# SBUF layout of an adaLN block kernel: setup and statistics buffers moved to the phase-one scope, and four residual-tile slots in the FFN phase

A Trainium2 kernel in raw Bass, reviewed for correctness before it was run.

## The reference

~~~python
import numpy as np
import jax
import jax.numpy as jnp
def _softmax(x, axis=-1):
    return jax.nn.softmax(x, axis=axis)
def _gelu(x):
    return jax.nn.gelu(x, approximate=True)
def _silu(x):
    return jax.nn.silu(x)
def _sigmoid(x):
    return jax.nn.sigmoid(x)
def _layernorm(x, axis=-1, eps=1e-05):
    m = jnp.mean(x, axis=axis, keepdims=True)
    v = jnp.var(x, axis=axis, keepdims=True)
    return (x - m) / jnp.sqrt(v + eps)
def _scatter_add(tgt, idx, src, axis=0):
    return tgt.at[idx].add(src)
def _segment_sum(src, seg, n):
    return jax.ops.segment_sum(src, seg, n)
kernel_name = 'mk_adaln_d1_jaxref_r4_e0a3e5'
def setup_inputs(seed: int=0):
    np.random.seed(seed)
    _w = jnp.asarray
    def _L0_attn_setup():
        import math
        import jax, jax.numpy as jnp
        import numpy as np
        IN_F, OUT_F, HID = (1024, 1024, 1024)
        WINDOW, STRIPES = (6, 3)
        def make_sparse_mask(n_in=IN_F, n_out=OUT_F, window=WINDOW, stripes=STRIPES):
            m = np.zeros((n_in, n_out), dtype=np.float32)
            stride = int(math.sqrt(n_in))
            for k in range(stripes):
                ps = stride * k
                for i in range(0, n_in, window):
                    m[ps + i:ps + i + window, i:i + window] = 1.0
            mb = m.astype(bool)
            return jnp.asarray((mb | mb.T).astype(np.float32))
        key = jax.random.key(seed)
        k1, k2, k3, k4 = jax.random.split(key, 4)
        scale = 1.0 / math.sqrt(IN_F)
        x = jax.random.normal(k1, (8, 192, IN_F), dtype=jnp.float32)
        w1 = jax.random.normal(k2, (HID, IN_F), dtype=jnp.float32) * scale
        w2 = jax.random.normal(k3, (OUT_F, HID), dtype=jnp.float32) * scale
        b2 = jax.random.normal(k4, (OUT_F,), dtype=jnp.float32) * scale
        return {'x': x, 'w1': w1, 'w2': w2, 'b2': b2, 'sparse_mask': make_sparse_mask()}
    _L0_attn_in = _L0_attn_setup()
    def _L0_ffn_setup():
        import jax, jax.numpy as jnp
        import numpy as np
        HIDDEN = 1024
        INTER = 2752
        RANK = 256
        B, S = (2, 512)
        key = jax.random.key(seed)
        ks = jax.random.split(key, 7)
        sc = 0.02
        return {'x': jax.random.normal(ks[0], (B, S, HIDDEN), dtype=jnp.float32), 'U1': jax.random.normal(ks[1], (HIDDEN, RANK), dtype=jnp.float32) * sc, 'V1': jax.random.normal(ks[2], (RANK, 2 * INTER), dtype=jnp.float32) * sc, 'U2': jax.random.normal(ks[3], (INTER, RANK), dtype=jnp.float32) * sc, 'V2': jax.random.normal(ks[4], (RANK, HIDDEN), dtype=jnp.float32) * sc, 'b1': jax.random.normal(ks[5], (2 * INTER,), dtype=jnp.float32) * sc, 'b2': jax.random.normal(ks[6], (HIDDEN,), dtype=jnp.float32) * sc}
    _L0_ffn_in = _L0_ffn_setup()
    _L0_c = _w((lambda *s: np.random.randn(*s).astype(np.float32) * 0.05)(8, 1024))
    _L0_wmod = _w((lambda *s: np.random.randn(*s).astype(np.float32) * 0.05)(1024, 6 * 1024) * 1024 ** (-0.5))
    _d = {'L0_attn_x': _L0_attn_in['x'], 'L0_attn_w1': _L0_attn_in['w1'], 'L0_attn_w2': _L0_attn_in['w2'], 'L0_attn_b2': _L0_attn_in['b2'], 'L0_attn_sparse_mask': _L0_attn_in['sparse_mask'], 'L0_ffn_U1': _L0_ffn_in['U1'], 'L0_ffn_V1': _L0_ffn_in['V1'], 'L0_ffn_U2': _L0_ffn_in['U2'], 'L0_ffn_V2': _L0_ffn_in['V2'], 'L0_ffn_b1': _L0_ffn_in['b1'], 'L0_ffn_b2': _L0_ffn_in['b2'], 'L0_c': _L0_c, 'L0_wmod': _L0_wmod}
    _x0 = _d['L0_attn_x']
    _d['L0_attn_x'] = jax.random.normal(jax.random.fold_in(jax.random.key(seed), 1), (8, 512, 1024), dtype=_x0.dtype)
    del _x0
    return _d
def reference(L0_attn_x, L0_attn_w1, L0_attn_w2, L0_attn_b2, L0_attn_sparse_mask, L0_ffn_U1, L0_ffn_V1, L0_ffn_U2, L0_ffn_V2, L0_ffn_b1, L0_ffn_b2, L0_c, L0_wmod):
    def _L0_attn_ref(x, w1, w2, b2, sparse_mask):
        import math
        import jax, jax.numpy as jnp
        import numpy as np
        IN_F, OUT_F, HID = (1024, 1024, 1024)
        WINDOW, STRIPES = (6, 3)
        def make_sparse_mask(n_in=IN_F, n_out=OUT_F, window=WINDOW, stripes=STRIPES):
            m = np.zeros((n_in, n_out), dtype=np.float32)
            stride = int(math.sqrt(n_in))
            for k in range(stripes):
                ps = stride * k
                for i in range(0, n_in, window):
                    m[ps + i:ps + i + window, i:i + window] = 1.0
            mb = m.astype(bool)
            return jnp.asarray((mb | mb.T).astype(np.float32))
        attn = jnp.einsum('ds,td->st', w1, w2) * sparse_mask
        y = jnp.einsum('bds,st->bdt', x, attn) + b2
        return jax.nn.gelu(y, approximate=False)
    def _L0_ffn_ref(x, U1, V1, U2, V2, b1, b2):
        import jax, jax.numpy as jnp
        import numpy as np
        HIDDEN = 1024
        INTER = 2752
        RANK = 256
        B, S = (2, 512)
        P = jnp.einsum('bsh,hr->bsr', x, U1)
        H = jnp.einsum('bsr,rf->bsf', P, V1) + b1
        gate, up = (H[..., :INTER], H[..., INTER:])
        act = jax.nn.silu(gate) * up
        Z = jnp.einsum('bsi,ir->bsr', act, U2)
        out = jnp.einsum('bsr,rh->bsh', Z, V2) + b2
        return out
    x = L0_attn_x
    mod = (_silu(L0_c) @ L0_wmod).reshape(L0_c.shape[0], 6, 1, -1)
    sa, ca, ga, sb, cb, gb = (mod[:, 0], mod[:, 1], mod[:, 2], mod[:, 3], mod[:, 4], mod[:, 5])
    ga = (2 * (ga >= 0) - 1) * jnp.maximum(jnp.abs(ga), 0.25)
    gb = (2 * (gb >= 0) - 1) * jnp.maximum(jnp.abs(gb), 0.25)
    h = _layernorm(x, axis=-1) * (1 + ca) + sa
    x = x + ga * _L0_attn_ref(h, L0_attn_w1, L0_attn_w2, L0_attn_b2, L0_attn_sparse_mask)
    h = _layernorm(x, axis=-1) * (1 + cb) + sb
    x = x + gb * _L0_ffn_ref(h, L0_ffn_U1, L0_ffn_V1, L0_ffn_U2, L0_ffn_V2, L0_ffn_b1, L0_ffn_b2)
    return x
_drawn_inputs = setup_inputs
def setup_inputs(seed=0):
    import zlib
    import numpy as np
    out = dict(_drawn_inputs(seed))
    spreads = {}
    factors = {'L0_attn_b2': 8.0,
     'L0_ffn_U1': 8.0,
     'L0_ffn_V1': 8.0,
     'L0_ffn_U2': 8.0,
     'L0_ffn_V2': 8.0,
     'L0_ffn_b1': 26.064,
     'L0_ffn_b2': 64.0}
    for name, (base, spread) in spreads.items():
        noise = np.random.default_rng([zlib.crc32(name.encode()), seed]).standard_normal(out[name].shape)
        drawn = base * np.exp(spread * noise) if base else spread * noise
        out[name] = jnp.asarray(drawn.astype(out[name].dtype))
    for name, factor in factors.items():
        out[name] = (out[name] * factor).astype(out[name].dtype)
    return out
~~~

## The kernel before

This version passed the check below.

Parts that the change does not touch are left out, as marked.

~~~python
from contextlib import ExitStack
import concourse.bass as bass
from concourse import mybir
F32 = mybir.dt.float32
F32R = mybir.dt.float32r
I32 = mybir.dt.int32
ACT = mybir.ActivationFunctionType
ALU = mybir.AluOpType
AX = mybir.AxisListType
P = 128
EPS = 1e-5
GATE_FLOOR = 0.25
def adaln_block(nc, x, w1, w2t, b2, mask, u1, v1, u2, v2, b1_main, b1_tail, b2f, ct, wmod, out):
    NB, TOK, D = x.shape
    FB = D // P
    TT = TOK // P
    R = u1.shape[1]
    RB = R // P
    INTER = u2.shape[0]
    IB = -(-INTER // P)
    HALF = 512
    NH = D // HALF
    width = [min(P, INTER - P * i) for i in range(IB)]
    assert width[-1] == P // 2 and TOK == HALF and IB % 2 == 0 and NB % 2 == 0 and RB == 2
    BAND = 3 * P
    def band_cols(s):
        return max(0, P * (s - 1)), min(D, P * (s + 2))
    off_band = []
    for s in range(FB):
        lo_c, hi_c = band_cols(s)
        for a, e in ((0, lo_c), (hi_c, D)):
            while a < e:
                off_band.append((s, a, min(a + HALF, e)))
                a = min(a + HALF, e)
    SCALE1, BETA1, GA, SCALE2, BETA2 = 0, FB, 2 * FB, 3 * FB, 4 * FB
    NCOL = 4 * FB + RB
    x_tiles = x.rearrange("b (n p) d -> b p n d", p=P)
    out_tiles = out.rearrange("b (n p) d -> b n p d", p=P)
    x2_dram = nc.dram_tensor("x2_dram", [NB, TOK, D], F32, kind="Internal").ap()
    x2_store = x2_dram.rearrange("b (n p) d -> b p n d", p=P)
    x2_tiles = x2_dram.rearrange("b (n p) d -> b n p d", p=P)
    pt_dram = nc.dram_tensor("pt_dram", [NB, P, 2, RB, TOK], F32, kind="Internal").ap()
    gb_dram = nc.dram_tensor("gb_dram", [NB, 1, D], F32, kind="Internal").ap()
    with ExitStack() as ctx:
        def sem(name):
            return ctx.enter_context(nc.semaphore(name))
        def buf(scope, name, shape, dt=F32):
            return scope.enter_context(nc.sbuf_tensor(name, shape, dt))
        bank = ctx.enter_context(nc.psum_tensor("bank", [P, 8, HALF], F32))
        ident = buf(ctx, "ident", [P, P])
        table = buf(ctx, "table", [P, NB, NCOL])
        b1_sb = buf(ctx, "b1_sb", [P, IB, 2])
        b2_sb = buf(ctx, "b2_sb", [P, FB])
        minus_half = buf(ctx, "minus_half", [P, TT])
        tick = buf(ctx, "tick", [P, 1])
        off_any = buf(ctx, "off_any", [P, len(off_band)])
        off_max = buf(ctx, "off_max", [P, 1])
        dense_flag = buf(ctx, "dense_flag", [P, 1])
        c_sb = buf(ctx, "c_sb", [P, FB, NB])
        c_pad = buf(ctx, "c_pad", [P, FB, 32])
        mod_sum = buf(ctx, "mod_sum", [P, 4, NB])
        gate_sign = buf(ctx, "gate_sign", [P, 4, NB])
        gate_size = buf(ctx, "gate_size", [P, 4, NB])
        gate_big = buf(ctx, "gate_big", [P, 4, NB])
        gb_feat = buf(ctx, "gb_feat", [P, FB, NB])
        gb_rows = buf(ctx, "gb_rows", [FB * NB, P])
        bn1 = buf(ctx, "bn1", [P, TT, 2, 6])
        bn2 = buf(ctx, "bn2", [P, TT, 2, 6])
        mv1 = buf(ctx, "mv1", [P, TT, 2])
        mv2 = buf(ctx, "mv2", [P, TT, 2])
        ve1 = buf(ctx, "ve1", [P, TT])
        ve2 = buf(ctx, "ve2", [P, TT])
        rstd1 = buf(ctx, "rstd1", [P, TT])
        rstd2 = buf(ctx, "rstd2", [P, TT])
        now1 = buf(ctx, "now1", [P, FB])
        now_beta = buf(ctx, "now_beta", [P, FB])
        now_ga = buf(ctx, "now_ga", [P, FB])
        now2 = buf(ctx, "now2", [P, FB + RB])
        eps = buf(ctx, "eps", [P, TT])
        p01 = ctx.enter_context(ExitStack())
        attn_hi = buf(p01, "attn_hi", [P, FB, D], F32R)
        with ExitStack() as staging:
            masked = buf(staging, "masked", [P, FB, D])
        off_junk = masked[:, 0, 0:HALF]
        attn_lo = buf(p01, "attn_lo", [P, FB, D], F32R)
        sh = buf(p01, "sh", [P, 2, FB, NB])
        sh_hi = buf(p01, "sh_hi", [P, 2, FB, NB], F32R)
        sh_lo = buf(p01, "sh_lo", [P, 2, FB, NB], F32R)
        with ExitStack() as p0:
            w1_sb = buf(p0, "w1_sb", [P, FB, D])
            w2t_sb = buf(p0, "w2t_sb", [P, FB, D])
            mask_sb = buf(p0, "mask_sb", [P, FB, D])
            wm_sb = buf(p0, "wm_sb", [P, 3, FB, HALF])
        with ExitStack() as p1:
            xs = buf(p1, "xs", [P, TT, D])
            h1_hi = buf(p1, "h1_hi", [P, FB, TOK], F32R)
            h1_lo = buf(p1, "h1_lo", [P, FB, TOK], F32R)
            xr = buf(p1, "xr", [P, TT, D])
            nrm = buf(p1, "nrm", [P, TT, D])
            g = buf(p1, "g", [P, FB, TOK])
            h2_hi = buf(p1, "h2_hi", [P, FB, TOK], F32R)
            h2_lo = buf(p1, "h2_lo", [P, FB, TOK], F32R)
            u1_hi = buf(p1, "u1_hi", [P, FB, R], F32R)
            u1_lo = buf(p1, "u1_lo", [P, FB, R], F32R)
            pt_st = buf(p1, "pt_st", [P, 2, RB, TOK], F32R)
            beta_rows = pt_st[0:NB, 1].bitcast(F32)
            mod_rows = pt_st[:, 0].bitcast(F32)
        p01.close()
        p2 = ctx
        v1_hi = buf(p2, "v1_hi", [P, RB, 2 * INTER], F32R)
        v1_lo = buf(p2, "v1_lo", [P, RB, 2 * INTER], F32R)
        with ExitStack() as p2a:
            raw = buf(p2a, "raw", [P, 3, RB * HALF])
        x2t = buf(p2, "x2t", [P, 2, D])
        ffn = buf(p2, "ffn", [P, 2, HALF])
        pt = buf(p2, "pt", [P, 2, 2, RB, TOK], F32R)
        u2_hi = buf(p2, "u2_hi", [P, IB, R], F32R)
        u2_lo = buf(p2, "u2_lo", [P, IB, R], F32R)
        v2_hi = buf(p2, "v2_hi", [P, RB, D], F32R)
        v2_lo = buf(p2, "v2_lo", [P, RB, D], F32R)
        act = buf(p2, "act", [P, 2, TOK])
        act_hi = buf(p2, "act_hi", [P, 4, TOK], F32R)
        act_lo = buf(p2, "act_lo", [P, 4, TOK], F32R)
        z_hi = buf(p2, "z_hi", [P, RB, TOK], F32R)
        z_lo = buf(p2, "z_lo", [P, RB, TOK], F32R)
        gb_bc = buf(p2, "gb_bc", [P, D])
        b2f_bc = buf(p2, "b2f_bc", [P, D])
        const_in = sem("const_in")
        w_in = [sem(f"w_in{k}") for k in range(FB)]
        mask_in = sem("mask_in")
        wm_in = [sem(f"wm_in{i}") for i in range(4)]
        consts_made = sem("consts_made")
        zero_made = sem("zero_made")
        c_ready = sem("c_ready")
        dve_step = sem("dve_step")
        off_known = sem("off_known")
        flag_known = sem("flag_known")
        attn_mm = sem("attn_mm")
        masked_ready = sem("masked_ready")
        attn_hi_ready = sem("attn_hi_ready")
        attn_lo_ready = sem("attn_lo_ready")
        dn_mm = sem("dn_mm")
        dn_masked = sem("dn_masked")
        dn_hi = sem("dn_hi")
        dn_lo = sem("dn_lo")
        mod_mm = sem("mod_mm")
        mod_rows_ready = sem("mod_rows_ready")
        mod_turned = sem("mod_turned")
        mod_read = sem("mod_read")
        mod_placed = sem("mod_placed")
        sh_hi_ready = sem("sh_hi_ready")
        sh_lo_ready = sem("sh_lo_ready")
        gb_turned = sem("gb_turned")
# ... lines 154 to 182 left out
        gelu_done = sem("gelu_done")
        g_ready = sem("g_ready")
        back_done = sem("back_done")
        x2_ready = sem("x2_ready")
        p_done = sem("p_done")
        pt_hi_ready = sem("pt_hi_ready")
        pt_lo_ready = sem("pt_lo_ready")
        pt_out = sem("pt_out")
        raw_in = [sem(f"raw_in{i}") for i in range(3)]
        w_hi_ready = sem("w_hi_ready")
        w_ready = sem("w_ready")
        pt_in = [sem("pt_in0"), sem("pt_in1")]
        gate_done = sem("gate_done")
        up_done = sem("up_done")
        silu_done = sem("silu_done")
        act_done = sem("act_done")
        act_hi_ready = sem("act_hi_ready")
        act_lo_ready = sem("act_lo_ready")
        z_step = sem("z_step")
        z_hi_ready = sem("z_hi_ready")
        z_lo_ready = sem("z_lo_ready")
        o_mm = sem("o_mm")
        ffn_sum = sem("ffn_sum")
        ffn_ready = sem("ffn_ready")
        out_ready = sem("out_ready")
        b2f_in = sem("b2f_in")
        gb_in = sem("gb_in")
        x2t_in = [sem("x2t_in0"), sem("x2t_in1")]
        out_stored = sem("out_stored")
        NCHUNK = wmod.shape[1] // HALF
        wm_view = wmod.rearrange("(k p) n -> p k n", p=P)
        SA, CA, GA_KIND, SB, CB, GB_KIND = range(6)
        KINDS = [CA, SA, GA_KIND, CB, SB, GB_KIND]
        WM_PLACE = [0, 1, 2, 0, 1, 0, 1, 0, 1, 0, 3, 3]
        def chunk_cols(q):
            return slice(KINDS[q // 2] * D + q % 2 * HALF, KINDS[q // 2] * D + (q % 2 + 1) * HALF)
        late_chunk = xs[:].rearrange("p n d -> p (n d)").rearrange("p (k c) -> p k c", k=FB)
        def wm_chunk(q):
            return late_chunk if WM_PLACE[q] == 3 else wm_sb[:, WM_PLACE[q]]
        def before(q):
            return [c for c in range(q) if WM_PLACE[c] == WM_PLACE[q]]
        BACK_LAG, T1_LAG = 1, 2
        def at_start(b, early=True):
            return isinstance(b, int) and b == 0 and early
        def turn1(b):
            return 0 if isinstance(b, int) and b == 0 else b * 16 - 8
        def turn2(b):
            return b * 16 + (8 if isinstance(b, int) and b == NB - 1 else 16)
        UP = INTER + width[-1]
        GROUPS = [(a, min(a + HALF, INTER)) for a in range(0, INTER, HALF)]
        v1_view = v1.rearrange("(k p) f -> p k f", p=P)
        v2_view = v2.rearrange("(k p) f -> p k f", p=P)
        pieces = []
        piece_of = {}
        for q, (a, e) in enumerate(GROUPS):
            for name, base, at in (("gate", 0, 0), ("up", INTER, UP)):
                whole = (e - a) // P * P
                spans = [(a, e, a)] if name == "gate" or whole == e - a else \
                    [(a, a + whole, a), (a + whole, e, INTER - UP)]
                pieces.append([(v1_view[:, :, base + f:base + l], P, RB, l - f, RB * (f - a),
                                v1_hi[:, :, at + to:at + to + l - f], v1_lo[:, :, at + to:at + to + l - f])
                               for f, l, to in spans])
                piece_of[name, q] = len(pieces)
            full, rest = (e - a) // P, (e - a) % P
            i0 = a // P
            parts = [(u2[a:a + full * P, :].rearrange("(i p) r -> p i r", p=P), P, full, R, 0,
                      u2_hi[:, i0:i0 + full, :], u2_lo[:, i0:i0 + full, :])]
            if rest:
                parts.append((u2[a + full * P:e, :].rearrange("(i p) r -> p i r", i=1), rest, 1, R, full * R,
                              u2_hi[0:rest, i0 + full:i0 + full + 1, :],
                              u2_lo[0:rest, i0 + full:i0 + full + 1, :]))
            pieces.append(parts)
            piece_of["u2", q] = len(pieces)
        for h in range(NH):
            pieces.append([(v2_view[:, :, h * HALF:(h + 1) * HALF], P, RB, HALF, 0,
                            v2_hi[:, :, h * HALF:(h + 1) * HALF], v2_lo[:, :, h * HALF:(h + 1) * HALF])])
        PIECES = len(pieces)
        def raw_part(slot, part):
# ... lines 261 to 264 left out
        for m, parts in enumerate(pieces):
            seen[m % 3] += 16 * len(parts)
            raw_count.append(seen[m % 3])
        BAND_ORDER = [6, 7] + list(range(6))
        block = ctx.enter_context(nc.Block())
        @block.sync
        def _(sp):
            sp.dma_start(c_sb[:], ct.rearrange("(k p) b -> p k b", p=P)).then_inc(const_in, 16)
            sp.dma_start(b2_sb[:], b2[:, :]).then_inc(const_in, 16)
            sp.dma_start(b1_sb[:, 0:IB - 1, :], b1_main[:, :, :]).then_inc(const_in, 16)
            sp.dma_start(b1_sb[0:width[-1], IB - 1:IB, :], b1_tail[:, :, :]).then_inc(const_in, 16)
# ... lines 276 to 286 left out
            sp.wait_ge(mod_mm, 1)
            sp.dma_start(xs[:, 0:TT // 2, :], x_tiles[0, :, 0:TT // 2, :]).then_inc(xs_first, 16)
            sp.dma_start(xs[:, TT // 2:TT, :], x_tiles[0, :, TT // 2:TT, :]).then_inc(xs_in, 16)
            for q in range(2, 4):
                wm_load(q)
# ... lines 292 to 302 left out
            def iteration(b, has_y, has_prev, has_load, chunks=(), weights=False):
                if has_y:
                    if has_prev:
                        sp.wait_ge(x2_out, b * 32)
                    else:
                        sp.wait_ge(u1_ready, 1)
                    for half in range(2):
                        n = slice(half * TT // 2, (half + 1) * TT // 2)
                        sp.dma_start(xr[:, n, :], x_tiles[b, :, n, :]).then_inc(xr_in[half], 16)
                for q in chunks:
                    if q == NCHUNK - 2:
# ... lines 314 to 321 left out
                if has_y:
                    sp.wait_ge(x2_ready, b * 8 + 4)
                    sp.dma_start(x2_store[b, :, 0:TT // 2, :], xr[:, 0:TT // 2, :]).then_inc(x2_out, 16)
                if has_prev:
                    sp.wait_ge(pt_lo_ready, b * 2)
# ... lines 327 to 331 left out
                        raw_load(m)
                if has_y:
                    sp.wait_ge(n2_ready, b * 4 + 4)
                    sp.dma_start(x2_store[b, :, TT // 2:TT, :], xr[:, TT // 2:TT, :]).then_inc(x2_out, 16)
                if weights:
                    for m in range(3, 5):
                        raw_load(m)
            iteration(0, True, False, True, (6, 7))
            with sp.Fori(1, NB - 2) as b:
                iteration(b, True, True, True)
            iteration(NB - 2, True, True, False, (10,))
            iteration(NB - 1, True, True, False, (11,), True)
            sp.wait_ge(pt_lo_ready, 2 * NB)
            sp.dma_start(pt_dram[NB - 1], pt_st[:].bitcast(F32)).then_inc(pt_out, 16)
            sp.wait_ge(gb_ready, 1)
            for k in range(FB):
                sp.dma_start(gb_dram[:, 0, k * P:(k + 1) * P], gb_rows[k * NB:(k + 1) * NB, :]).then_inc(gb_out, 16)
            for m in range(5, PIECES):
                raw_load(m)
                if m == 6:
                    sp.wait_ge(x2_out, 32 * NB)
                    sp.dma_start(pt[:, 1].bitcast(F32), pt_dram[1]).then_inc(pt_in[1], 16)
            sp.wait_ge(pt_out, 16 * NB)
            sp.wait_ge(gb_out, 16 * FB)
            sp.dma_start(b2f_bc[:], b2f[:, :].broadcast_to([P, D])).then_inc(b2f_in, 16)
            sp.wait_ge(w_ready, PIECES)
            def tile_in(b, n):
                sp.dma_start(x2t[:, n % 2, :], x2_tiles[b, n]).then_inc(x2t_in[n % 2], 16)
            def batch(b, q, last):
                if not last and not at_start(b):
                    sp.wait_ge(gate_done, b * IB)
                    sp.dma_start(pt[:, 1 - q].bitcast(F32), pt_dram[b + 1]).then_inc(pt_in[1 - q], 16)
                if not at_start(b):
                    sp.wait_ge(ffn_ready, b * 8)
                sp.dma_start(gb_bc[:], gb_dram[b].broadcast_to([P, D])).then_inc(gb_in, 16)
                for n in range(TT):
                    sp.wait_ge(out_ready, b * 8 + 2 * n + 2)
                    sp.dma_start(out_tiles[b, n], x2t[:, n % 2, :]).then_inc(out_stored, 16)
                    sp.wait_ge(out_stored, b * 64 + 16 * n + 16)
                    if n < 2:
                        tile_in(b, n + 2)
                    elif not last:
                        tile_in(b + 1, n - 2)
            tile_in(0, 0)
            tile_in(0, 1)
            batch(0, 0, False)
            with sp.Fori(1, NB // 2) as i:
                batch(i * 2 - 1, 1, False)
                batch(i * 2, 0, False)
            batch(NB - 1, 1, True)
            sp.wait_ge(out_stored, 64 * NB)
        @block.tensor
        def _(pe):
            def three(acc, s_hi, s_lo, m_hi, m_lo, start, stop):
                nc.tensor.matmul(acc, s_hi, m_hi, start=start, stop=False)
                nc.tensor.matmul(acc, s_hi, m_lo, start=False, stop=False)
                return nc.tensor.matmul(acc, s_lo, m_hi, start=False, stop=stop)
            def attn_product(acc, s, a, e):
                for k in range(FB):
                    last = nc.tensor.matmul(acc, w1_sb[:, k, s * P:(s + 1) * P], w2t_sb[:, k, a:e],
                                            start=(k == 0), stop=(k == FB - 1))
                return last
            for k in range(FB):
                pe.wait_ge(w_in[k], 32)
                for s in BAND_ORDER:
                    a, e = band_cols(s)
                    last = nc.tensor.matmul(bank[:, s, 0:e - a], w1_sb[:, k, s * P:(s + 1) * P], w2t_sb[:, k, a:e],
                                            start=(k == 0), stop=(k == FB - 1))
                    if k == FB - 1:
                        last.then_inc(attn_mm, 1)
            pe.wait_ge(flag_known, 1)
            dense = nc.tensor.value_load(dense_flag[0:1, 0:1].bitcast(I32))
            with nc.tensor.If(dense != 0):
                pe.wait_ge(masked_ready, FB)
                for n, (s, a, e) in enumerate(off_band):
                    if n >= 2:
                        pe.wait_ge(dn_masked, n - 1)
                    attn_product(bank[:, n % 2, 0:e - a], s, a, e).then_inc(dn_mm, 1)
            def mod_product(q, rows_bank):
                pe.wait_ge(wm_in[WM_PLACE[q]], 16 * len(before(q)) + 16)
                if q >= 2:
                    pe.wait_ge(mod_rows_ready, q - 1)
                for k in range(FB):
                    j = k % 4
                    last = nc.tensor.matmul(bank[32 * j:32 * j + 32, rows_bank, :], c_pad[:, k, :],
                                            wm_chunk(q)[:, k, :], start=(k < 4), stop=(k >= 4),
                                            skip_group_check=True)
                last.then_inc(mod_mm, 1)
            def mod_turn(q, turn_bank):
# ... lines 421 to 423 left out
                for j in range(4):
                    cols = slice(j * P, (j + 1) * P)
                    last = nc.tensor.transpose(bank[:, turn_bank, cols], mod_rows[:, q % 2, cols], ident[:])
                last.then_inc(mod_turned, 1)
            def mod_pair(q):
# ... lines 429 to 440 left out
            def turn(number, k):
                if not (isinstance(number, int) and number < 2):
                    pe.wait_ge(lo_ready, number - 1)
                for n in range(TT):
                    last = nc.tensor.transpose(bank[:, 2 + k % 2, n * P:(n + 1) * P],
                                               nrm[:, n, k * P:(k + 1) * P], ident[:])
                last.then_inc(turned, 1)
            pe.wait_ge(n1_ready, 4)
            for k in range(FB):
                turn(k, k)
                if k == 1:
                    mod_product(2, 6)
                elif k == 3:
                    mod_product(3, 7)
                elif k == 5:
                    mod_turn(2, 4)
            mod_turn(3, 5)
# ... lines 458 to 475 left out
            with nc.tensor.If(dense != 0):
                pe.wait_ge(dn_lo, len(off_band))
                for part in by_bank(off_band):
                    attn_shift(*part, False, False)
# ... lines 480 to 532 left out
            def p_product(b, k):
# ... lines 534 to 540 left out
                if k == FB - 1:
                    last.then_inc(p_done, 1)
            def iteration(b, has_y, has_prev, has_next):
                for t in range(FB):
# ... lines 545 to 591 left out
            nc.tensor.transpose(bank[0:FB * NB, 4, 0:P], gb_feat[:].rearrange("p k b -> p (k b)"),
                                ident[:]).then_inc(gb_turned, 1)
            iteration(NB, False, True, False)
            def h_waits(b, q, i):
# ... lines 596 to 599 left out
            def h_part(q, i, acc, name, v_hi, v_lo):
                if i % 4 == 0 or i == IB - 1:
                    pe.wait_ge(w_ready, piece_of[name, i // 4])
                for r in range(RB):
                    last = three(acc, v_hi[:, r], v_lo[:, r], pt[:, q, 0, r, :], pt[:, q, 1, r, :],
# ... lines 605 to 621 left out
            def z_product(b, q, i):
                pe.wait_ge(act_lo_ready, b * IB + i + 1)
                if i % 4 == 0:
                    pe.wait_ge(w_ready, piece_of["u2", i // 4])
                if at_start(b, i == 0):
                    pe.wait_ge(gb_ready, 1)
# ... lines 628 to 673 left out
        def _(ae):
            ae.wait_ge(const_in, 64)
            ae.wait_ge(zero_made, 1)
            nc.scalar.activation(c_pad[:, :, 0:NB], c_sb[:], ACT.Silu).then_inc(c_ready, 1)
            for n, s in enumerate(BAND_ORDER):
                a, e = band_cols(s)
# ... lines 680 to 696 left out
            def gelu(b, t):
                ae.wait_ge(y_done, b * 8 + t + 1)
                nc.scalar.activation(g[:, t, :], bank[:, t % 2, :], ACT.Gelu,
                                     bias=now_beta[:, t:t + 1]).then_inc(gelu_done, 1)
            def load_now1(b):
                if not at_start(b):
                    ae.wait_ge(lo_ready, turn1(b - 1) + FB)
                    ae.wait_ge(y_done, b * 8)
                nc.scalar.activation(now1[:], table[:, b, SCALE1:SCALE1 + FB], ACT.Copy).then_inc(now1_ready, 1)
                ae.wait_ge(now1_ready, b + 1)
            def iteration(b, has_y, has_prev, has_next):
                def load_ga():
                    nc.scalar.activation(now_ga[:], table[:, b, GA:GA + FB], ACT.Copy).then_inc(now_ga_ready, 1)
                if has_y:
                    if not has_prev:
# ... lines 712 to 737 left out
                for step in range(FB + T1_LAG):
                    if has_next and step >= T1_LAG:
                        hi(turn1(b + 1), step - T1_LAG, h1_hi, now1)
                    if has_prev and step == FB:
                        ae.wait_ge(p_done, b)
                        if not at_start(b - 1):
                            ae.wait_ge(pt_out, b * 16 - 16)
                        for r in range(RB):
                            nc.scalar.activation(pt_st[:, 0, r, :], bank[:, 6 + r, :], ACT.Identity,
                                                 bias=now2[:, FB + r:FB + r + 1]).then_inc(pt_hi_ready, 1)
            ae.wait_ge(mod_placed, 2)
            load_now1(0)
# ... lines 750 to 792 left out
        def _(dve):
# ... lines 794 to 799 left out
            for n, (s, a, e) in enumerate(off_band):
                link(nc.vector.tensor_scalar(off_junk[:, 0:e - a], mask_sb[:, s, a:e], 0.0, 0.0, ALU.not_equal,
                                             ALU.max, accum_out=off_any[:, n:n + 1]))
            nc.vector.tensor_reduce(off_max[:], off_any[:], AX.X, ALU.max).then_inc(off_known, 1)
            def mask_product(src_bank, s, a, e, ready):
                nc.vector.tensor_tensor(masked[:, s, a:e], bank[:, src_bank, 0:e - a], mask_sb[:, s, a:e],
# ... lines 806 to 835 left out
            def mod_place(q, turn_bank):
# ... lines 837 to 840 left out
                parts = bank[:, turn_bank, :].rearrange("p (k j c) -> p k c j", k=4, j=4)[:, :, 0:NB, :]
                nc.vector.tensor_reduce(mod_sum[:], parts, AX.X, ALU.add).then_inc(mod_read, 1)
                dve.wait_ge(mod_read, q + 1)
                if kind in (SA, SB):
# ... lines 845 to 862 left out
            def stats1(b, halves):
                for m in halves:
# ... lines 865 to 868 left out
                    n, h = m // NH, m % NH
                    nc.vector.bn_stats(bn1[:, n, h, :], xs[:, n, h * HALF:(h + 1) * HALF]).then_inc(bn_done, 1)
            def aggregate(bn, mv, n, count, ready):
                if count is not None:
# ... lines 873 to 897 left out
            def iteration(b, has_y, has_prev, has_next):
# ... lines 899 to 928 left out
                for step in range(FB + T1_LAG):
                    k = step - BACK_LAG
                    if has_y and 0 <= k < FB:
# ... lines 932 to 935 left out
                        half = xr[:, n, h * HALF:(h + 1) * HALF]
                        nc.vector.tensor_tensor(half, bank[:, 4 + h, :], half, ALU.add).then_inc(x2_ready, 1)
                    if has_next and step >= T1_LAG:
                        lo(turn1(b + 1), step - T1_LAG, h1_hi, h1_lo, now1)
                    if has_y and 0 <= k < FB:
                        dve.wait_ge(x2_ready, b * 8 + k + 1)
                        nc.vector.bn_stats(bn2[:, n, h, :], half).then_inc(bn_done, 1)
                        if h == 1:
                            after = b * 16 + 16 if has_next else b * 16 + 8
# ... lines 945 to 969 left out
            nc.vector.tensor_tensor(table[:, :, BETA1:BETA1 + FB].rearrange("p b t -> p t b"),
                                    bank[:, 2, 0:FB * NB].rearrange("p (t b) -> p t b", t=FB),
                                    b2_sb[:].unsqueeze(2).to_broadcast([P, FB, NB]), ALU.add).then_inc(table_ready, 1)
            iteration(0, True, False, True)
            iteration(1, True, True, True)
# ... lines 975 to 977 left out
            dve.wait_ge(gb_turned, 1)
            nc.vector.tensor_copy(gb_rows[:], bank[0:FB * NB, 4, 0:P]).then_inc(gb_ready, 1)
            iteration(NB, False, True, False)
            def multiply(b, q, i):
# ... lines 982 to 997 left out
            def batch(b, q, last):
# ... lines 999 to 1002 left out
                for r in range(RB):
                    dve.wait_ge(z_hi_ready, b * 2 + r + 1)
                    nc.vector.tensor_tensor(z_lo[:, r, :], bank[:, 4 + r, :], z_hi[:, r, :],
                                            ALU.subtract).then_inc(z_lo_ready, 1)
                if not last:
                    multiply(b + 1, 1 - q, 0)
                if isinstance(b, int) and b == 0:
                    dve.wait_ge(b2f_in, 16)
                for m in range(TT * NH):
                    cols = slice((m % NH) * HALF, (m % NH + 1) * HALF)
                    dve.wait_ge(o_mm, b * 8 + m + 1)
                    if not at_start(b, m < 2):
                        dve.wait_ge(out_ready, b * 8 + max(m - 1, 0))
                    nc.vector.tensor_tensor(ffn[:, m % 2, :], bank[:, 6 + m % 2, :], b2f_bc[:, cols],
                                            ALU.add).then_inc(ffn_sum, 1)
                    if m == 0:
                        dve.wait_ge(gb_in, b * 16 + 16)
                    dve.wait_ge(ffn_sum, b * 8 + m + 1)
                    nc.vector.tensor_tensor(ffn[:, m % 2, :], ffn[:, m % 2, :], gb_bc[:, cols],
                                            ALU.mult).then_inc(ffn_ready, 1)
                    if m == 3 and not last:
                        multiply(b + 1, 1 - q, 1)
                    if m == 5 and not last:
                        act_lo_part(b + 1, 1 - q, 0)
            multiply(0, 0, 0)
# ... lines 1028 to 1035 left out
        def _(pool):
            nc.gpsimd.memset(c_pad[:], 0.0).then_inc(zero_made, 1)
            nc.gpsimd.memset(ident[:], 0.0).then_inc(zero_made, 1)
            nc.gpsimd.memset(minus_half[:], -0.5).then_inc(zero_made, 1)
            nc.gpsimd.memset(eps[:], EPS).then_inc(zero_made, 1)
            pool.wait_ge(zero_made, 4)
            nc.gpsimd.affine_select(out=ident[:], in_=ident[:], compare_op=ALU.not_equal, fill=1.0, base=0,
                                    pattern=[[-1, P]], channel_multiplier=1).then_inc(consts_made, 1)
            pool.wait_ge(off_known, 1)
            nc.gpsimd.partition_all_reduce(dense_flag[:], off_max[:], P, bass.bass_isa.ReduceOp.max)\
                .then_inc(flag_known, 1)
            def rstd(mv, ve, dst, mv_ready, count, ve_count, ready):
                pool.wait_ge(mv_ready, count)
                nc.gpsimd.tensor_tensor(ve[:], mv[:, :, 1], eps[:], ALU.add).then_inc(ve_ready, 1)
                pool.wait_ge(ve_ready, ve_count)
                nc.gpsimd.tensor_tensor(dst[:], ve[:], minus_half[:], ALU.pow).then_inc(ready, 1)
            def gate(b, t):
                if t == 0:
                    pool.wait_ge(now_ga_ready, b + 1)
                pool.wait_ge(gelu_done, b * 8 + t + 1)
                nc.gpsimd.tensor_tensor(g[:, t, :], g[:, t, :], now_ga[:, t:t + 1].to_broadcast([P, TOK]),
                                        ALU.mult).then_inc(g_ready, 1)
            rstd(mv1, ve1, rstd1, mv1_ready, 4, 1, rstd1_ready)
            pool.wait_ge(u1_in, 16)
            pool.wait_ge(attn_lo_ready, FB)
            pool.wait_ge(mod_mm, 3)
            u1_raw = xr[:, 0:2, :].rearrange("p n d -> p (n d)").rearrange("p (k r) -> p k r", k=FB)
            nc.gpsimd.tensor_copy(u1_hi[:], u1_raw).then_inc(u1_hi_ready, 1)
            pool.wait_ge(u1_hi_ready, 1)
            nc.gpsimd.tensor_tensor(u1_lo[:], u1_raw, u1_hi[:], ALU.subtract).then_inc(u1_ready, 1)
            def iteration(b, has_next):
                for t in range(5):
                    gate(b, t)
                if has_next:
                    rstd(mv1, ve1, rstd1, mv1_ready, b * 4 + 8, b * 2 + 2, rstd1_ready)
                for t in range(5, FB):
                    gate(b, t)
                rstd(mv2, ve2, rstd2, mv2_ready, b * 4 + 4, b * 2 + 3 if has_next else b * 2 + 2, rstd2_ready)
            with pool.Fori(0, NB - 1) as b:
                iteration(b, True)
            iteration(NB - 1, False)
            pool.wait_ge(y_done, FB * NB)
            pool.wait_ge(mod_mm, NCHUNK)
            done = [0]
            for m, parts in enumerate(pieces):
                if m == piece_of["u2", 0] - 1:
                    pool.wait_ge(x2_out, 32 * NB)
                    pool.wait_ge(turned, 2 * FB * NB)
                    pool.wait_ge(back_done, FB * NB)
                if m == PIECES - NH:
                    pool.wait_ge(pt_out, 16 * NB)
                pool.wait_ge(raw_in[m % 3], raw_count[m])
                for n, part in enumerate(parts):
                    src, hi_dst, lo_dst = raw_part(m % 3, part), part[5], part[6]
                    nc.gpsimd.tensor_copy(hi_dst, src).then_inc(w_hi_ready, 1)
                    done[0] += 1
                    pool.wait_ge(w_hi_ready, done[0])
                    last = nc.gpsimd.tensor_tensor(lo_dst, src, hi_dst, ALU.subtract)
                last.then_inc(w_ready, 1)
            def residual(b):
                for m in range(TT * NH):
                    n, h = m // NH, m % NH
                    half = x2t[:, n % 2, h * HALF:(h + 1) * HALF]
                    if h == 0:
                        pool.wait_ge(x2t_in[n % 2], b * 32 + 16 * (n // 2) + 16)
                    pool.wait_ge(ffn_ready, b * 8 + m + 1)
                    nc.gpsimd.tensor_tensor(half, ffn[:, m % 2, :], half, ALU.add).then_inc(out_ready, 1)
            with pool.Fori(0, NB) as b:
                residual(b)
_NAMES = ["x", "w1", "w2t", "b2", "mask", "u1", "v1", "u2", "v2", "b1_main", "b1_tail", "b2f", "ct", "wmod"]
def kernel(**inputs):
    import numpy as np
    import concourse.bacc as bacc
    from concourse.bass_utils import run_bass_kernel_spmd as run
    def get(name):
        return np.asarray(inputs["L0_" + name])
    b1 = get("ffn_b1").reshape(2, -1)
    inter = b1.shape[1]
    whole = inter // P * P
    assert whole < inter
    laid = {
        "x": get("attn_x"),
        "w1": get("attn_w1"),
        "w2t": get("attn_w2").T,
        "b2": get("attn_b2").reshape(-1, P).T,
        "mask": get("attn_sparse_mask"),
        "u1": get("ffn_U1"),
        "v1": get("ffn_V1"),
        "u2": get("ffn_U2"),
        "v2": get("ffn_V2"),
        "b1_main": b1[:, :whole].reshape(2, -1, P).transpose(2, 1, 0),
        "b1_tail": b1[:, whole:].T.reshape(inter - whole, 1, 2),
# ... lines 1128 to 1133 left out
    for name in _NAMES:
        a = np.ascontiguousarray(laid[name])
        arrays[f"in_{name}"] = a
        args.append(nc.dram_tensor(f"in_{name}", a.shape, mybir.dt.from_np(a.dtype), kind="ExternalInput").ap())
    out = nc.dram_tensor("out", laid["x"].shape, F32, kind="ExternalOutput").ap()
# ... lines 1139 to 1142 left out
~~~

## The change

The small constant, modulation and statistics buffers are needed only in phase one, so they move from the kernel-wide scope to the end of the phase-one scope. The SBUF this frees in the FFN phase lets `x2t` hold one slot per token tile, `TT` of them instead of two, each with its own load semaphore. The next batch's tile then loads as soon as the tile in that slot has been stored. `ffn` moves to a later place in the layout, and the weight split gains one wait because `u2_lo` now reaches further.

~~~diff
--- before.py
+++ after.py
@@ -46,38 +46,9 @@
             return ctx.enter_context(nc.semaphore(name))
         def buf(scope, name, shape, dt=F32):
             return scope.enter_context(nc.sbuf_tensor(name, shape, dt))
         bank = ctx.enter_context(nc.psum_tensor("bank", [P, 8, HALF], F32))
-        ident = buf(ctx, "ident", [P, P])
-        table = buf(ctx, "table", [P, NB, NCOL])
         b1_sb = buf(ctx, "b1_sb", [P, IB, 2])
-        b2_sb = buf(ctx, "b2_sb", [P, FB])
-        minus_half = buf(ctx, "minus_half", [P, TT])
-        tick = buf(ctx, "tick", [P, 1])
-        off_any = buf(ctx, "off_any", [P, len(off_band)])
-        off_max = buf(ctx, "off_max", [P, 1])
-        dense_flag = buf(ctx, "dense_flag", [P, 1])
-        c_sb = buf(ctx, "c_sb", [P, FB, NB])
-        c_pad = buf(ctx, "c_pad", [P, FB, 32])
-        mod_sum = buf(ctx, "mod_sum", [P, 4, NB])
-        gate_sign = buf(ctx, "gate_sign", [P, 4, NB])
-        gate_size = buf(ctx, "gate_size", [P, 4, NB])
-        gate_big = buf(ctx, "gate_big", [P, 4, NB])
-        gb_feat = buf(ctx, "gb_feat", [P, FB, NB])
-        gb_rows = buf(ctx, "gb_rows", [FB * NB, P])
-        bn1 = buf(ctx, "bn1", [P, TT, 2, 6])
-        bn2 = buf(ctx, "bn2", [P, TT, 2, 6])
-        mv1 = buf(ctx, "mv1", [P, TT, 2])
-        mv2 = buf(ctx, "mv2", [P, TT, 2])
-        ve1 = buf(ctx, "ve1", [P, TT])
-        ve2 = buf(ctx, "ve2", [P, TT])
-        rstd1 = buf(ctx, "rstd1", [P, TT])
-        rstd2 = buf(ctx, "rstd2", [P, TT])
-        now1 = buf(ctx, "now1", [P, FB])
-        now_beta = buf(ctx, "now_beta", [P, FB])
-        now_ga = buf(ctx, "now_ga", [P, FB])
-        now2 = buf(ctx, "now2", [P, FB + RB])
-        eps = buf(ctx, "eps", [P, TT])
         p01 = ctx.enter_context(ExitStack())
         attn_hi = buf(p01, "attn_hi", [P, FB, D], F32R)
         with ExitStack() as staging:
             masked = buf(staging, "masked", [P, FB, D])
@@ -104,16 +75,44 @@
             u1_lo = buf(p1, "u1_lo", [P, FB, R], F32R)
             pt_st = buf(p1, "pt_st", [P, 2, RB, TOK], F32R)
             beta_rows = pt_st[0:NB, 1].bitcast(F32)
             mod_rows = pt_st[:, 0].bitcast(F32)
+            ident = buf(p1, "ident", [P, P])
+            table = buf(p1, "table", [P, NB, NCOL])
+            b2_sb = buf(p1, "b2_sb", [P, FB])
+            minus_half = buf(p1, "minus_half", [P, TT])
+            tick = buf(p1, "tick", [P, 1])
+            off_any = buf(p1, "off_any", [P, len(off_band)])
+            off_max = buf(p1, "off_max", [P, 1])
+            dense_flag = buf(p1, "dense_flag", [P, 1])
+            c_sb = buf(p1, "c_sb", [P, FB, NB])
+            c_pad = buf(p1, "c_pad", [P, FB, 32])
+            mod_sum = buf(p1, "mod_sum", [P, 4, NB])
+            gate_sign = buf(p1, "gate_sign", [P, 4, NB])
+            gate_size = buf(p1, "gate_size", [P, 4, NB])
+            gate_big = buf(p1, "gate_big", [P, 4, NB])
+            gb_feat = buf(p1, "gb_feat", [P, FB, NB])
+            gb_rows = buf(p1, "gb_rows", [FB * NB, P])
+            bn1 = buf(p1, "bn1", [P, TT, 2, 6])
+            bn2 = buf(p1, "bn2", [P, TT, 2, 6])
+            mv1 = buf(p1, "mv1", [P, TT, 2])
+            mv2 = buf(p1, "mv2", [P, TT, 2])
+            ve1 = buf(p1, "ve1", [P, TT])
+            ve2 = buf(p1, "ve2", [P, TT])
+            rstd1 = buf(p1, "rstd1", [P, TT])
+            rstd2 = buf(p1, "rstd2", [P, TT])
+            now1 = buf(p1, "now1", [P, FB])
+            now_beta = buf(p1, "now_beta", [P, FB])
+            now_ga = buf(p1, "now_ga", [P, FB])
+            now2 = buf(p1, "now2", [P, FB + RB])
+            eps = buf(p1, "eps", [P, TT])
         p01.close()
         p2 = ctx
         v1_hi = buf(p2, "v1_hi", [P, RB, 2 * INTER], F32R)
         v1_lo = buf(p2, "v1_lo", [P, RB, 2 * INTER], F32R)
         with ExitStack() as p2a:
             raw = buf(p2a, "raw", [P, 3, RB * HALF])
-        x2t = buf(p2, "x2t", [P, 2, D])
-        ffn = buf(p2, "ffn", [P, 2, HALF])
+        x2t = buf(p2, "x2t", [P, TT, D])
         pt = buf(p2, "pt", [P, 2, 2, RB, TOK], F32R)
         u2_hi = buf(p2, "u2_hi", [P, IB, R], F32R)
         u2_lo = buf(p2, "u2_lo", [P, IB, R], F32R)
         v2_hi = buf(p2, "v2_hi", [P, RB, D], F32R)
@@ -122,8 +121,9 @@
         act_hi = buf(p2, "act_hi", [P, 4, TOK], F32R)
         act_lo = buf(p2, "act_lo", [P, 4, TOK], F32R)
         z_hi = buf(p2, "z_hi", [P, RB, TOK], F32R)
         z_lo = buf(p2, "z_lo", [P, RB, TOK], F32R)
+        ffn = buf(p2, "ffn", [P, 2, HALF])
         gb_bc = buf(p2, "gb_bc", [P, D])
         b2f_bc = buf(p2, "b2f_bc", [P, D])
         const_in = sem("const_in")
         w_in = [sem(f"w_in{k}") for k in range(FB)]
@@ -206,9 +206,9 @@
         ffn_ready = sem("ffn_ready")
         out_ready = sem("out_ready")
         b2f_in = sem("b2f_in")
         gb_in = sem("gb_in")
-        x2t_in = [sem("x2t_in0"), sem("x2t_in1")]
+        x2t_in = [sem(f"x2t_in{n}") for n in range(TT)]
         out_stored = sem("out_stored")
         NCHUNK = wmod.shape[1] // HALF
         wm_view = wmod.rearrange("(k p) n -> p k n", p=P)
         SA, CA, GA_KIND, SB, CB, GB_KIND = range(6)
@@ -355,9 +355,9 @@
             sp.wait_ge(gb_out, 16 * FB)
             sp.dma_start(b2f_bc[:], b2f[:, :].broadcast_to([P, D])).then_inc(b2f_in, 16)
             sp.wait_ge(w_ready, PIECES)
             def tile_in(b, n):
-                sp.dma_start(x2t[:, n % 2, :], x2_tiles[b, n]).then_inc(x2t_in[n % 2], 16)
+                sp.dma_start(x2t[:, n, :], x2_tiles[b, n]).then_inc(x2t_in[n], 16)
             def batch(b, q, last):
                 if not last and not at_start(b):
                     sp.wait_ge(gate_done, b * IB)
                     sp.dma_start(pt[:, 1 - q].bitcast(F32), pt_dram[b + 1]).then_inc(pt_in[1 - q], 16)
@@ -365,16 +365,14 @@
                     sp.wait_ge(ffn_ready, b * 8)
                 sp.dma_start(gb_bc[:], gb_dram[b].broadcast_to([P, D])).then_inc(gb_in, 16)
                 for n in range(TT):
                     sp.wait_ge(out_ready, b * 8 + 2 * n + 2)
-                    sp.dma_start(out_tiles[b, n], x2t[:, n % 2, :]).then_inc(out_stored, 16)
+                    sp.dma_start(out_tiles[b, n], x2t[:, n, :]).then_inc(out_stored, 16)
                     sp.wait_ge(out_stored, b * 64 + 16 * n + 16)
-                    if n < 2:
-                        tile_in(b, n + 2)
-                    elif not last:
-                        tile_in(b + 1, n - 2)
-            tile_in(0, 0)
-            tile_in(0, 1)
+                    if not last:
+                        tile_in(b + 1, n)
+            for n in range(TT):
+                tile_in(0, n)
             batch(0, 0, False)
             with sp.Fori(1, NB // 2) as i:
                 batch(i * 2 - 1, 1, False)
                 batch(i * 2, 0, False)
@@ -1081,8 +1079,10 @@
                 if m == piece_of["u2", 0] - 1:
                     pool.wait_ge(x2_out, 32 * NB)
                     pool.wait_ge(turned, 2 * FB * NB)
                     pool.wait_ge(back_done, FB * NB)
+                if m == piece_of["u2", len(GROUPS) - 1] - 1:
+                    pool.wait_ge(p_done, NB)
                 if m == PIECES - NH:
                     pool.wait_ge(pt_out, 16 * NB)
                 pool.wait_ge(raw_in[m % 3], raw_count[m])
                 for n, part in enumerate(parts):
@@ -1094,11 +1094,11 @@
                 last.then_inc(w_ready, 1)
             def residual(b):
                 for m in range(TT * NH):
                     n, h = m // NH, m % NH
-                    half = x2t[:, n % 2, h * HALF:(h + 1) * HALF]
+                    half = x2t[:, n, h * HALF:(h + 1) * HALF]
                     if h == 0:
-                        pool.wait_ge(x2t_in[n % 2], b * 32 + 16 * (n // 2) + 16)
+                        pool.wait_ge(x2t_in[n], b * 16 + 16)
                     pool.wait_ge(ffn_ready, b * 8 + m + 1)
                     nc.gpsimd.tensor_tensor(half, ffn[:, m % 2, :], half, ALU.add).then_inc(out_ready, 1)
             with pool.Fori(0, NB) as b:
                 residual(b)
~~~

## The check

The check is the build for the chip, then a run in the instruction-level simulator with its race detector on. The run must end, and the outputs must be finite and agree with the reference within bounds. The ways it can end:

A. it passes
B. a data race: two accesses to the same memory (SBUF, PSUM or DRAM) that nothing orders, a PSUM bank conflict among them
C. a semaphore race: a wait that different increments can meet, or an increment or clear that is not ordered with a wait and can change what the wait sees
D. deadlock or hang: instructions wait on each other for ever, whether the build finds the cycle, the simulator stops, or the run times out
E. NaN or inf turns up in an output or on the way
F. wrong values: finite, but they differ from the reference by more than the check allows
G. a read of memory that was never written or still holds another tile's data, or an access out of bounds
H. the build refuses the kernel: no space, an operand or instruction that the hardware rules do not allow, or a check of the builder such as low-precision accumulation
I. the chip stops the program with an error

## The review, before the run

The main risk is address reuse, because every FFN-phase buffer after `raw` has moved over phase-one memory. Offsets below are bytes per partition from the start of `attn_hi`, which is also where `v1_hi` starts.

**Phase one.** `attn_hi`/`attn_lo`/`sh*` 0–67072, `xs` –83456, `h1_hi` –99840, `h1_lo` –116224, `xr` –132608, `nrm` –148992, `g` –165376, `h2_hi` –181760, `h2_lo` –198144, `u1_hi` –206336, `u1_lo` –214528, `pt_st` –222720, `ident` –223232, then `table` and the rest. The p0 buffers end at 214528, so the moved buffers do not touch weights, mask or `wm_sb`.

**FFN phase.** `v1_*` –88064, `raw` 88064–100352, `x2t` 88064–104448, `pt` –120832, `u2_hi` –143360, `u2_lo` –165888, `v2_*` –182272, `act` –186368, `act_hi` –194560, `act_lo` –202752, `z_hi` –206848, `z_lo` –210944, `ffn` –215040, `gb_bc` –219136, `b2f_bc` –223232.

**Space.** The phase-one peak holds the same buffers as before, about 228 KB. The FFN phase is about 223.4 KB, below that peak, which already built.

**New overlaps and what orders them**
- `x2t` over `raw` and `h1_lo`: SP waits `w_ready, PIECES`. Pool raises that only after `y_done, FB * NB` and after reading every raw piece.
- `pt[:, 0]` (104448–112640) stays inside `h1_lo`, as before. Its load is in omitted lines, but the memory it replaces is the same buffer.
- `pt[:, 1]` covers 4608 bytes of `xr`, where it covered 512. `sp.wait_ge(x2_out, 32 * NB)` precedes the load. The last counted store itself follows `n2_ready`, so all reads of `xr` are over.
- `u2_hi`/`u2_lo` over `xr`, `nrm` and `g`: covered by the `x2_out`, `turned` and `back_done` waits at the first u2 piece.
- `u2_lo[:, 21]` reaches 512 bytes into `h2_hi`. Only the last u2 piece (m = 17) writes it, and `pool.wait_ge(p_done, NB)` sits exactly there. `p_done` rises once in each of iterations 1..NB, so NB is reached. PE gives it before any FFN `w_ready` wait, so no cycle forms.
- `v2_*` over `h2_hi`/`h2_lo`: `pt_out, 16 * NB` at m = 18 implies all P products.
- `act*` and `z_*` over `h2_lo`, `u1_hi` and `u1_lo`: ACT waited for `p_done, NB`, and DVE needs the `pt_hi_ready` that follows it before forming the last low half of `pt_st`.
- `ffn` over the tail of `u1_lo` and 512 bytes of `pt_st`: the first write follows `dve.wait_ge(b2f_in, 16)`, whose DMA SP issues after `pt_out, 16 * NB`.
- `gb_bc` over `pt_st`: issued on SP after the same wait.

**Least trusted place.** The last 512 bytes of `b2f_bc` land exactly on `ident`. The last phase-one transposes feed `turned`, the h2 split, `p_done`, `pt_lo_ready` and `pt_out`. The gate transpose feeds `gb_turned`, `gb_ready` and `gb_out`. SP waits on both ends before the load. Only an FFN-phase use of `ident` in omitted lines would break this. The visible FFN output is token-major (z against v2, bias added by DVE) and shows no need for a transpose. `b2f_bc` ends where `table` begins, so no other moved buffer is overwritten.

**Slots and counts.** `tile_in(b, n)` gives one 16 per batch to `x2t_in[n]`, and pool waits `b * 16 + 16`. The load for b + 1 is issued only after `out_ready` and `out_stored, b * 64 + 16 * n + 16` for that slot. So one load is in flight per semaphore, and no store is still reading the slot. SP runs b = 0, then 1..6 in the loop, then 7 with `last`. That gives eight loads per slot and 32 stores, which meets `out_stored, 64 * NB`. Pool's eight residual trips match.

**Unchanged.** The `ffn` double-buffer waits, the `gb_bc` wait on `ffn_ready`, PSUM use and arithmetic. `b1_sb`, which the FFN still needs, stays in the kernel-wide scope. Two more semaphores are small against the 256 on the core, of which some are reserved.

Chances: A 0.89, B 0.04, C 0.01, D 0.01, E 0.01, F 0.02, G 0.01, H 0.01, I 0.00.

Forecast: A.

## The result

The version passed the check.

## Which parts matter

Each of these was run through the same check:

- the change without its part at lines 210 to 359 (from `x2t_in = [sem("x2t_in0"), sem("x2t_in1")]`) of the kernel before: was refused by the build ("IndexError: list index out of range /   line 1139, in kernel: adaln_block(nc, *args, out) /   line 1033, in adaln_block: @block.gpsimd")
- the change without its part at lines 369 to 376 (from `sp.dma_start(out_tiles[b, n], x2t[:, n % 2, :]).then_inc(out_stored, 1`) of the kernel before: gave wrong values ("output 0 (8, 512, 1024): relative error 9.957e-01 (under 2e-2 is asked for); farthest at (7, 425, 85): -3498.125244140625 for 1609.977783203125")
- the change without its part at lines 1085 to 1100 (from `if m == PIECES - NH:`) of the kernel before: deadlocked ("DeadlockException: Deadlock detected! / simulate(): machine quiescent with 19 timeline(s) still parked — deadlock: /   core 0 I-3887: parked on DeviceAcquire { device: Engine { engine: PE, component: WAIT_STAGE }, role: OTHER, parts: DeviceParts { mask: 65535, mode: 0 } }")

## Why

The change does two things. It lays FFN-phase buffers over other phase-one bytes, and it gives `x2t` one slot per tile. The full version passed. The failures of the three part-out runs bear on the slots and their semaphores; the third run also left out one layout wait.

**Slots and loads.** `tile_in(b, n)` adds 16 to `x2t_in[n]` once per batch, and Pool waits `b * 16 + 16`. SP runs batch 0, then 1 to 6 in `sp.Fori(1, NB // 2)`, then 7 with `last`. That makes eight loads per slot. Slot n is reloaded only after `sp.wait_ge(out_stored, b * 64 + 16 * n + 16)`, so no store is still reading it. Eight batches of four stores give 512, which is `64 * NB`.

- With the old list and `tile_in` kept, only two semaphores exist, while `residual` indexes `x2t_in[n]` up to n = 3. The build stopped with "IndexError: list index out of range".
- With the old stores kept, tile 2 is stored from slot 0 and tile 3 from slot 1, which still hold the finished tiles 0 and 1. The run gave relative error 9.957e-01. Its farthest point, token 425, lies in tile 3.
- With the old Pool part kept, Pool in `residual(1)`, m = 0, waits for 48 on `x2t_in[0]` before the add that raises `out_ready` past 8. SP in `batch(1)`, n = 0, waits for `out_ready` 10 before `tile_in(2, 0)`, the third load of that slot. Only 32 has arrived, so Pool waits for SP and SP for Pool. The message names PE among the parked timelines; this cycle is counted from the code.

**Layout.**

- `x2t` covers `raw` and part of `h1_lo`. `sp.wait_ge(w_ready, PIECES)` precedes its first load.
- `pt[:, 1]` covers 4608 bytes of `xr`. `sp.wait_ge(x2_out, 32 * NB)` precedes the load.
- `ffn` covers the end of `u1_lo` and 512 bytes of `pt_st`. `dve.wait_ge(b2f_in, 16)` precedes its first write, and SP issues that DMA after `pt_out, 16 * NB`.
- `b2f_bc` ends at 223232, over all of `ident`. SP's waits on `pt_out` and `gb_out` follow the last P products and the gate transpose. A larger FFN layout would have reached `table`.
- `u2_lo[:, 21]` enters `h2_hi` by 512 bytes, in piece m = 17, where `pool.wait_ge(p_done, NB)` was added.

**Not settled.** No run moved a buffer back or removed a layout wait by itself. The third run dropped the `p_done` wait and the residual change together, and the counts of the latter already explain its deadlock. SP also issues `raw_load(17)` only after `sp.wait_ge(pt_lo_ready, 2 * NB)`, and ACT takes `p_done` before it raises `pt_hi_ready`. The new wait may therefore already be implied; the low-half code that would complete that chain is in left-out lines. Removing it alone was not run.

## On a chip

The simulator checked order and values for this build; a run on a chip was not run. The Trainium skill's "SBUF — State Buffer" puts about 208 KiB per partition in use beside the DMA descriptor scratch, while the code here lays out about 228 KB (some 222 KiB) in phase one, before and after the change. The build accepted it and every DMA in view is issued from SP, but nothing shown says how those top bytes behave on a chip.

## The review in hindsight

The review forecast A, and that was right. The step that decided it was the table of byte offsets for both phases, followed by one ordering line for each new overlap, with the end of `b2f_bc` on `ident` named as the least trusted place. Its slot count, "one 16 per batch to `x2t_in[n]`", is the count that the part-out deadlock turns on.

One point went unexamined. The review says of the last u2 piece that "`pool.wait_ge(p_done, NB)` sits exactly there", and rests the safety of those 512 bytes of `h2_hi` on that line alone. Pieces from m = 5 on are loaded only after SP's `pt_lo_ready, 2 * NB`, which seems to give the same order by another route. This does not change the forecast, but it would have shown that the wait may be a guard rather than the thing that keeps the order.

## What to carry to other kernels

When a ring goes from two slots to one per tile, the semaphore list, the loads, the stores, the consumer and its wait formula must change together. Here each of the three groups left out failed in its own way: an index error, wrong values and a deadlock. When buffers move between scopes, write both layouts as byte ranges and name the wait that ends the old use before the new first write. A part-out run that reverts two things at once does not show that both were needed.
